# A change to a kernel

A Trainium2 kernel in Tile. Each change is traced through the code before it is run; then its result is given, and at the end why.

## The inputs

The reference program's inputs, by name, type and shape:

~~~text
x: float32 [8, 64, 128, 128]
L0_conv_w1: float32 [32, 64, 3, 3]
L0_conv_b1: float32 [32]
L0_conv_w2: float32 [9, 32, 1, 1]
L0_conv_b2: float32 [9]
L1_conv_norm1_w: float32 [64]
L1_conv_norm1_b: float32 [64]
L1_conv_norm2_w: float32 [64]
L1_conv_norm2_b: float32 [64]
L1_conv_pe_norm_w: float32 [64]
L1_conv_pe_norm_b: float32 [64]
L1_conv_m_norm_w: float32 [2, 64]
L1_conv_in_proj_w: float32 [2, 256, 64]
L1_conv_conv_w: float32 [2, 2, 128, 4]
L1_conv_conv_b: float32 [2, 2, 128]
L1_conv_xproj_w: float32 [2, 2, 36, 128]
L1_conv_dtproj_w: float32 [2, 2, 128, 4]
L1_conv_dtproj_b: float32 [2, 2, 128]
L1_conv_A_log: float32 [2, 2, 128, 16]
L1_conv_Dp: float32 [2, 2, 128]
L1_conv_outproj_w: float32 [2, 64, 128]
L1_conv_normf_w: float32 [64]
L1_conv_resconv_w: float32 [64, 64, 3, 3]
L1_conv_resconv_b: float32 [64]
L1_conv_dw1_w: float32 [64, 64, 1, 1]
L1_conv_dw1_b: float32 [64]
L1_conv_dw2_w: float32 [64, 1, 3, 3]
L1_conv_dw2_b: float32 [64]
L1_conv_ffn_in_w: float32 [340, 64, 1, 1]
L1_conv_ffn_dw_w: float32 [340, 1, 3, 3]
L1_conv_ffn_out_w: float32 [64, 170, 1, 1]
~~~

## The kernel

This version passes the check below. Parts that the changes do not touch are left out, as marked.

~~~python
from contextlib import ExitStack
import concourse.bass as bass
import concourse.tile as tile
from concourse import mybir
from concourse.masks import make_identity
from concourse._compat import with_exitstack
F32 = mybir.dt.float32
BF16 = mybir.dt.bfloat16
AF = mybir.ActivationFunctionType
ALU = mybir.AluOpType
AX = mybir.AxisListType
PSUM = bass.MemoryType.PSUM
P = 128
C = 64
HALF = 64
W = 128
ROWS = 4
N = ROWS * W
NCH = HALF // ROWS
DI = 128
DS = 16
DTR = 4
KC = 4
DEPTH = 2
HID = 170
REST_HID = HID - P
EPS = 1e-5
T = 1024
NT = 2 * NCH * N // T
PAD = KC - 1
G = 4
U = G * G
PW = W + 2
FEED, SCAN, MID, PROD, EXP, DECAY, REST = range(7)
IMAGE = 4 * NT * U
# ... lines 36 to 42 stand in the diff
    ((2, 0), (3, 0), (0, 0), (1, 0), (0, 1), (1, 1), (2, 1), (3, 1)),
)
@with_exitstack
def kernel_body(ctx: ExitStack, tc: tile.TileContext, a: dict, out: bass.AP):
    nc = tc.nc
    x = a["x"]
    B = x.shape[0]
    def logs_and_exps():
        nc.scalar.preload_act_table_set("natural_log_exp_and_others")
    def row(v):
        return v.rearrange("(c o) -> c o", o=1)
    wp = ctx.enter_context(tc.tile_pool(name="weights", bufs=1))
    def const(shape, name, dt=F32):
        return wp.tile(shape, dt, tag=name, name=name)
    dramp = ctx.enter_context(tc.tile_pool(name="spill", bufs=1, space=bass.MemoryType.DRAM))
    def dram(shape, name):
        return dramp.tile(shape, F32, tag=name, name=name + "_dram")
    def image(name):
        return dram([C, PW * PW + PW], name)
    def pixels(img):
        return img[:, 0 : PW * PW].rearrange("c (r w) -> c r w", w=PW)
    def clear(img, lo=0, hi=PW + 1):
        nc.sync.dma_start(
# ... lines 66 to 71 stand in the diff
        r = W // NCH
        nc.sync.dma_start(pixels(x_img)[:, 1 + r * i : 1 + r * i + r, 1 : W + 1], x[b, :, r * i : r * i + r, :])
    zero = const([C, PW], "zero")
    nc.vector.memset(zero, 0.0)
    ident = const([P, P], "ident")
    make_identity(nc, ident)
    identb = const([P, P], "identb", BF16)
# ... lines 79 to 105 left out
    wts = [const([65, N], f"wt{i}", BF16) for i in range(2)]
# ... lines 107 to 109 left out
    b1 = const([64, 1], "b1")
    w2v = const([65, 18], "w2v")
    w2a = const([64, 18], "w2a")
    hv = const([65, N], "hv")
    nc.vector.memset(hv[64:65, :], 1.0)
    wx = const([P, DEPTH, 2, 2, DI], "wx")
    wz = const([P, DEPTH, DI], "wz")
    wdt = const([P, DEPTH, 2, DI], "wdt")
    wbc = const([P, DEPTH, 2, 32], "wbc")
    wo = const([P, DEPTH, 2, 2, C], "wo")
    nc.gpsimd.memset(wo, 0.0)
    a_neg = const([P, DEPTH, 2, G, G], "a_neg")
    cbias = const([P, DEPTH, 2], "cbias")
    dtb = const([P, DEPTH, 2], "dtb")
    dskip = const([P, DEPTH, 2, DI], "dskip")
    vec = {}
# ... lines 126 to 136 stand in the diff
        v = t[:, 0 : 6 * 32].rearrange("p (i r m) -> p i r m", i=2, m=32)
        return v[:, 0], v[:, 1], t[:, 6 * 32 : FRONT_W]
    def mix_weights(t):
        v = t[:, 0:MIX_W].rearrange("p (w i r m) -> p w i r m", w=2, i=2, m=C)
        return [(v[:, w, 0], v[:, w, 1]) for w in range(2)]
    def ffn_weights(t):
        v = t[:, 0 : 18 * P].rearrange("p (i r g m) -> p i r g m", i=2, r=3, m=P)
        o = 18 * P + 2 * C
        return v[:, 0], v[:, 1], t[:, o - 2 * C : o - C], t[:, o - C : o], t[0:C, o : o + P], t[:, o + P : FFN_W]
    with tc.tile_pool(name="wspill", bufs=1) as fp, tc.tile_pool(name="wprep", bufs=2) as pp, \
            tc.tile_pool(name="wps", bufs=4, space=PSUM) as pps:
        with tc.manual_schedule():
            wt = [fp.tile([P, n], F32, tag=f"w{i}", name=f"w{i}") for i, n in enumerate((FRONT_W, MIX_W, FFN_W))]
            w1_pair, w1_last, dw1 = front_weights(wt[0])
            (dw2_pair, dw2_last), (wres_pair, wres_last) = mix_weights(wt[1])
            wpair, wlast, wout_a, wout_b, win_b, wtap_b = ffn_weights(wt[2])
            def twice(src, n, m, k=1):
                t = pp.tile([n, k, 2, m], F32, tag=f"twice{k * m}", name="twice")
                nc.vector.tensor_copy(t[:, :, 0, :], src.rearrange("n (m k) -> n k m", k=k))
                nc.scalar.copy(t[:, :, 1, :], src.rearrange("n (m k) -> n k m", k=k))
                return t.rearrange("n k h m -> n k (h m)")
            def turned(lhsT, rhs, m, n):
                t = pps.tile([P, N], F32, tag="wps", name="turned")
                nc.tensor.matmul(t[0:m, 0:n], lhsT, rhs, start=True, stop=True)
                return t
            def to_blocks(dst, t, k, n):
                half = dst.shape[1] // 2
                nc.vector.tensor_copy(dst[0:k, 0:n], t[0:k, 0:n])
                nc.scalar.copy(dst[k : 2 * k, half : half + n], t[k : 2 * k, 0:n])
            def by_taps(rows, taps, n, k):
                m = rows.shape[1]
                t = pp.tile([P, k, m], F32, tag=f"taps{k}", name="taps")
                nc.vector.tensor_tensor(
                    t[0:n], rows.rearrange("n (o m) -> n o m", o=1).to_broadcast([n, k, m]),
                    taps.rearrange("n (k o) -> n k o", o=1).to_broadcast([n, k, m]), ALU.mult,
                )
                return t[0:n]
# ... lines 174 to 205 stand in the diff
                nc.gpsimd.memset(t, 0.0)
            nc.gpsimd.memset(w2a, 0.0)
            nc.gpsimd.memset(w2v[0:64, :], 0.0)
            w1t = twice(w1n, 32, C, 9)
            resv = twice(resn, C, C, 9)
            for k in range(9):
                i, j = divmod(k, 3)
                t1 = turned(w1t[:, k, :], ident[0:32, 0:32], P, 32)
                tr = turned(resv[:, k, :], ident[0:C, 0:C], P, C)
                if j < 2:
                    lo = slice(C * j, C * j + C)
                    nc.vector.tensor_copy(w1_pair[lo, i, :], t1[lo, 0:32])
                    nc.scalar.copy(wres_pair[lo, i, :], tr[lo, 0:C])
                    nc.vector.tensor_scalar(dw2_pair[lo, i, :], ident[lo, lo], dw2n[lo, k : k + 1], None, ALU.mult)
                else:
                    nc.vector.tensor_copy(w1_last[:, i, :], t1[:, 0:32])
                    nc.scalar.copy(wres_last[:, i, :], tr[:, 0:C])
                    nc.vector.tensor_scalar(dw2_last[:, i, :], both, dw2n[:, k : k + 1], None, ALU.mult)
            to_blocks(w2a, turned(twice(w2n, 9, 32)[:, 0, :], ident[0:9, 0:9], 64, 9), 32, 9)
# ... lines 225 to 230 stand in the diff
                nc.scalar.copy(wout_b[C * h : C * h + REST_HID, :], t[0:REST_HID, 0:C])
            for (g, c0, r0, n), fn, fdn in parts:
                if g == 2:
                    nc.scalar.copy(win_b[:, c0 : c0 + n], turned(fn[0:n, :], ident[0:n, 0:n], C, n)[0:C, 0:n])
                    for h in range(2):
                        k0 = 9 * (c0 > 0)
                        nc.sync.dma_start(wtap_b[C * h : C * h + n, k0 : k0 + 9], fd[r0 : r0 + n, :])
                fn2 = by_taps(twice(fn[0:n, :], n, C)[:, 0, :], fdn[0:n, :], n, 9)
                for k in range(9):
                    i, j = divmod(k, 3)
                    t = turned(fn2[:, k, :], ident[0:n, 0:n], P, n)
                    if j < 2:
                        lo = C * j
# ... lines 244 to 251 stand in the diff
                negmask.rearrange("p (n o) -> p n o", o=1), ident.rearrange("p (d n) -> p n d", n=G), AX.X, ALU.add
            )
            nc.vector.tensor_scalar(negmask, negmask, -1.0, None, ALU.mult)
            for g in range(G):
                nc.vector.tensor_copy(
                    sel_d[:, g, :].rearrange("k (d n) -> k d n", n=G),
# ... lines 258 to 302 stand in the diff
                        m = pp.tile([P, G, G], F32, tag="am", name="am")
                        nc.vector.tensor_tensor(
                            m, t[:, 0:DS].rearrange("p (j n) -> p j n", n=G),
                            negmask.rearrange("p (o n) -> p o n", o=1).to_broadcast([P, G, G]), ALU.mult,
                        )
# ... lines 308 to 317 stand in the diff
    h1_dram = dram([NT, P, N], "h1")
    hn0_dram = [dram([C, NT * T + 2 * PAD], f"hn0{i}") for i in range(2)]
    hn1_dram = dram([C, NT * T + 2 * PAD], "hn1")
    x2_dram = dram([NCH, P, N], "x2")
    yf_dram = dram([NT, DI, T], "yf")
    for t in (*hn0_dram, hn1_dram):
# ... lines 324 to 328 left out
    def at(time, phase, fn, *args):
        steps.setdefault((time, phase), []).append((fn, args))
    inp = ctx.enter_context(tc.tile_pool(name="in", bufs=2))
    wk = ctx.enter_context(tc.tile_pool(name="wk", bufs=2))
    sd = ctx.enter_context(tc.tile_pool(name="between", bufs=3, space=bass.MemoryType.DRAM))
    pw = ctx.enter_context(tc.tile_pool(name="ps_w", bufs=1, space=PSUM))
    py = ctx.enter_context(tc.tile_pool(name="ps_y", bufs=1, space=PSUM))
    pm = ctx.enter_context(tc.tile_pool(name="ps_mm", bufs=1, space=PSUM))
    pb = ctx.enter_context(tc.tile_pool(name="ps_bg", bufs=1, space=PSUM))
    pa = ctx.enter_context(tc.tile_pool(name="ps_acc", bufs=1, space=PSUM))
    turn = [0]
    def w_tile(name):
        turn[0] ^= 1
        return pw.tile([P, T], F32, tag=f"w{turn[0]}", name=name)
    def mm_tile(name):
        return pm.tile([P, N], F32, tag="mm", name=name)
    def bg_tile(name):
# ... lines 346 to 351 stand in the diff
        return wk.tile([P, N], F32, tag="tmp", name=name, bufs=11)
    def window(img, name):
        return inp.tile([P, ROWS + 2, PW], F32, tag="win", name=name, bufs=4)
    def load_shifted(dst, img, c, h):
        for i in range(2):
            lo = PW * first_row(c, h) + i
            nc.sync.dma_start(
                dst[C * i : C * i + C].rearrange("p r w -> p (r w)"), img[:, lo : lo + (ROWS + 2) * PW]
            )
    def two_halves(outs, pair, last, wins, part, start=True, stop=True):
# ... lines 362 to 365 left out
        for h, o in enumerate(outs):
            rows, lo = slice(C * h, C * h + C), 2 - h
            nc.tensor.matmul(
                o, last[rows, part, :], wins[h][rows, part : part + ROWS, lo : W + lo],
                start=False, stop=stop and part == 2,
            )
    def load_window(dst, img, c):
        for h in range(2):
            lo = PW * first_row(c, h)
            nc.sync.dma_start(
                dst[C * h : C * h + C].rearrange("p r w -> p (r w)"), img[:, lo : lo + (ROWS + 2) * PW]
# ... lines 377 to 382 left out
    class Norm:
        def means(self, ps, sq):
            self.mp = ps("ms")
            for w in range(ROWS):
                nc.tensor.matmul(
                    self.mp[:, 2 * w : 2 * w + 2], sq[:, W * w : W * w + W], half_mean, start=True, stop=True
                )
        def means_out(self):
            self.r = wk.tile([P, 2 * ROWS], F32, tag="r", name="r", bufs=4)
            nc.scalar.activation(self.r, self.mp[:, 0 : 2 * ROWS], AF.Ln, bias=eps)
            nc.scalar.activation(self.r, self.r, AF.Exp, scale=-0.5)
        def spread(self, ps):
            self.rb = ps("rb")
# ... lines 396 to 403 left out
    def load_weights(i):
        Bg.weights = inp.tile([P, FFN_W], F32, tag="bgw", name="bgw", bufs=1)
        nc.sync.dma_start(Bg.weights[:, 0 : w_dram[i].shape[1]], w_dram[i])
    class Front:
        def __init__(self, b, c):
            self.b, self.c, self.p = b, c, b % 2
            self.n1, self.n2, self.n3 = Norm(), Norm(), Norm()
            self.t, self.wbk, self.alone = {}, {}, False
        def load_xa(self):
            self.xa = [window(x_img, "xa") for h in range(2)]
            for h in range(2):
                load_shifted(self.xa[h], x_img, self.c, h)
        def load_xb(self):
            self.xb = window(x_img, "xb")
            load_window(self.xb, x_img, self.c)
        def hidden(self, i):
# ... lines 420 to 423 left out
        def hidden_out(self):
# ... lines 425 to 427 left out
        def logits(self):
# ... lines 429 to 433 left out
        def less_max(self):
            shape = [P, 2 * ROWS, 9]
            lp = self.lp[:, 0 : 18 * ROWS].rearrange("p (g k) -> p g k", k=9)
            mx = wk.tile([P, 2 * ROWS, 1], F32, tag="mx", name="mx", bufs=1)
            nc.vector.tensor_reduce(mx, lp, AX.X, ALU.max)
            self.lg = wk.tile(shape, F32, tag="lg", name="lg", bufs=1)
            nc.vector.tensor_tensor(self.lg, lp, mx.to_broadcast(shape), ALU.subtract)
        def exps(self):
            nc.scalar.activation(self.lg, self.lg, AF.Exp)
        def sums(self):
            self.sm = wk.tile([P, 2 * ROWS, 1], F32, tag="sm", name="sm", bufs=1)
            nc.vector.tensor_reduce(self.sm, self.lg, AX.X, ALU.add)
            nc.vector.reciprocal(self.sm, self.sm)
        def softmax(self):
            nc.gpsimd.tensor_tensor(self.lg, self.lg, self.sm.to_broadcast([P, 2 * ROWS, 9]), ALU.mult)
            self.sp = wk.tile([P, ROWS, 3, 18], BF16, tag="sp", name="sp", bufs=1)
        def piece(self, i):
            nc.scalar.copy(self.sp[:, :, i, :], self.lg.rearrange("p (r h) k -> p r (h k)", h=2))
        def less_piece(self, i):
            lg = self.lg.rearrange("p (r h) k -> p r (h k)", h=2)
            nc.gpsimd.tensor_tensor(lg, lg, self.sp[:, :, i, :], ALU.subtract)
        def turn(self):
# ... lines 456 to 458 left out
        def turned(self):
            self.wt = wts[self.c % 2]
            nc.scalar.copy(self.wt[0:54, :], self.tp.rearrange("p r w -> p (r w)"))
        def weight(self, k):
            if not self.alone:
                self.wb = bg_tile("wb")
            else:
                if k % 2 == 0:
                    self.wbs = w_tile("wb")
                self.wb = self.wbs[:, N * (k % 2) : N * (k % 2) + N]
            self.wbk[k] = self.wb
            nc.tensor.matmul(self.wb, sel_k[:, k].rearrange("k h c -> k (h c)"), self.wt, start=True, stop=True)
        def weighted(self, k):
            self.t[k] = tmp("t")
            nc.vector.tensor_tensor(as_rows(self.t[k]), tap(self.xb, k), as_rows(self.wbk.pop(k)), ALU.mult)
        def gather(self, k):
            if self.alone and k == 0:
                self.x1 = self.t.pop(k)
            elif self.alone:
                nc.vector.tensor_tensor(self.x1, self.x1, self.t.pop(k), ALU.add)
            if self.alone:
                return
            if k == 0:
                self.acc = acc_tile("acc")
            nc.tensor.matmul(self.acc, ident, self.t.pop(k), start=(k == 0), stop=(k == 8))
        def filtered(self):
            if not self.alone:
                self.x1 = tmp("x1")
                nc.scalar.copy(self.x1, self.acc)
        def store_x1(self):
            nc.sync.dma_start(x1_dram[self.p][self.c], self.x1)
        def centered(self, ps, src):
            self.cp = ps("cp")
            nc.tensor.matmul(self.cp, center, getattr(self, src), start=True, stop=True)
        def centered_out(self):
            self.hc, self.sq = tmp("hc"), tmp("sq")
            nc.scalar.activation(self.sq, self.cp, AF.Square)
            nc.scalar.copy(self.hc, self.cp)
        def scaled(self, norm):
            nc.vector.tensor_tensor(self.hc, self.hc, norm.rb, ALU.mult)
# ... lines 499 to 507 stand in the diff
            nc.scalar.activation(self.dwt, self.dp, AF.Identity, bias=vec["dw1_b"])
        def store_rows(self, img, t):
            for h in range(2):
                r0 = 1 + first_row(self.c, h)
                nc.sync.dma_start(
                    pixels(img)[:, r0 : r0 + ROWS, 1 : W + 1], as_rows(getattr(self, t)[C * h : C * h + C, :])
                )
        def second_norm(self):
            self.h0, self.sq = self.hc, tmp("sq")
            nc.scalar.activation(self.h0, self.h0, AF.Identity, bias=vec["pe_norm_b"], scale=vec["pe_norm_w"])
            nc.scalar.activation(self.sq, self.h0, AF.Square)
        def store_h(self):
            nc.sync.dma_start(h0_dram[self.p][self.c], self.h0)
        def third_norm(self):
            self.hn = tmp("hn")
            nc.vector.tensor_tensor(self.hn, self.h0, self.n3.rb, ALU.mult)
        def store_hn(self):
            for h in range(2):
                lo = PAD + N * (2 * self.c + h)
                nc.sync.dma_start(hn0_dram[self.p][:, lo : lo + N], self.hn[C * h : C * h + C, :])
# ... lines 528 to 534 stand in the diff
            at(b + 5, DECAY, self.hidden_out)
            at(b + 21, REST, self.logits)
            at(b + 23, DECAY, self.less_max)
            at(b + 23, DECAY, self.exps)
            at(b + 25, MID, self.sums)
            at(b + 25, REST, self.softmax)
            for i in range(3):
                at(b + 26 + 2 * i, DECAY, self.piece, i)
                if i < 2:
                    at(b + 27 + 2 * i, REST, self.less_piece, i)
            at(b + 31, REST, self.turn)
            at(b + 32, DECAY, self.turned)
            at(a + 6, REST, self.load_xb)
            for k in range(9):
                t = a + k + (k >= 3)
                at(t + 11, DECAY, self.weight, k)
                at(t + 12, MID, self.weighted, k)
                at(t + 13, REST, self.gather, k)
            at(a + 23, DECAY, self.filtered)
            at(a + 23, REST, self.store_x1)
            at(a + 23, REST, self.centered, acc_tile, "x1")
            at(a + 24, DECAY, self.centered_out)
            at(a + 25, REST, lambda: n1.means(bg_tile, self.sq))
            at(a + 26, DECAY, n1.means_out)
            at(a + 27, REST, n1.spread, bg_tile)
            at(a + 29, MID, self.scaled, n1)
            at(a + 29, DECAY, self.first_norm)
            at(a + 30, REST, self.pointwise)
            at(a + 31, DECAY, self.pointwise_out)
            at(a + 31, REST, self.store_rows, dw_img[self.p], "dwt")
            at(a + 31, REST, self.centered, acc_tile, "xn")
            at(a + 32, DECAY, self.centered_out)
            at(a + 33, REST, lambda: n2.means(acc_tile, self.sq))
            at(a + 34, DECAY, n2.means_out)
            at(a + 35, REST, n2.spread, acc_tile)
            at(a + 37, MID, self.scaled, n2)
            at(a + 37, DECAY, self.second_norm)
            at(a + 37, REST, self.store_h)
            at(a + 38, REST, lambda: n3.means(bg_tile, self.sq))
            at(a + 39, DECAY, n3.means_out)
            end = a + (49 if self.c < NCH - 1 else 43)
# ... lines 576 to 587 stand in the diff
                setattr(self, name, [])
            getattr(self, name).append(window(img, name))
            load_shifted(getattr(self, name)[h], img, self.c, h)
        def conv(self, which, win, i):
            pair, last = mix_weights(Bg.weights)[which]
            if i == 0:
                self.cv = acc_tile("cv")
            outs = [self.cv[C * h : C * h + C, :] for h in range(2)]
            two_halves(outs, pair, last, getattr(self, win), i, stop=(which == 0))
        def branch_out(self):
            self.dwv = tmp("dwv")
            nc.scalar.activation(self.dwv, self.cv, AF.Identity, bias=vec["dw2_b"])
# ... lines 600 to 604 left out
        def load_x1(self):
            self.x1 = tmp("x1")
            nc.sync.dma_start(self.x1, x1_dram[self.p][self.c])
        def times(self):
            nc.vector.scalar_tensor_tensor(self.dwv, self.cv, vec["resconv_b"], self.dwv, ALU.add, ALU.mult)
        def plus(self):
            nc.gpsimd.tensor_tensor(self.x1, self.x1, self.dwv, ALU.add)
        def store_x2(self):
            nc.sync.dma_start(x2_dram[self.c], self.x1)
        def norm(self):
            nc.scalar.activation(self.hc, self.hc, AF.Identity, bias=vec["norm2_b"], scale=vec["norm2_w"])
        def plan(self, a):
            n1 = self.n1
            for h in range(2):
                at(a - 6 + h, REST, self.load_conv, dw_img[self.p], "dww", h)
                at(a - 4 + h, REST, self.load_conv, xm_img, "xmw", h)
            at(a - 1, REST, self.load_h)
            for i in range(3):
                at(a + i, REST, self.conv, 0, "dww", i)
                at(a + 3 + i, REST, self.conv, 1, "xmw", i)
            at(a + 3, DECAY, self.branch_out)
            at(a + 2, REST, self.load_x1)
            at(a + 5, REST, self.add_h)
            at(a + 8, MID, self.times)
            at(a + 8, REST, self.plus)
            at(a + 10, REST, self.store_x2)
            at(a + 10, REST, self.centered, bg_tile, "x1")
            at(a + 11, DECAY, self.centered_out)
            at(a + 12, REST, lambda: n1.means(bg_tile, self.sq))
            at(a + 13, DECAY, n1.means_out)
            at(a + 14, REST, n1.spread, bg_tile)
            at(a + 16, MID, self.scaled, n1)
            at(a + 16, DECAY, self.norm)
            at(a + 16, REST, self.store_rows, xn_img, "hc")
    def plan_mix(b, a, step):
        at(a - 4, REST, load_weights, 1)
        for c in range(NCH):
            Mix(b, c).plan(a + step * c)
    class Ffn:
        def __init__(self, b, c):
            self.b, self.c, self.alone = b, c, b == B - 1
            self.win, self.ga = {}, {}
        def load(self, h):
            if not self.alone:
                self.win[h] = window(xn_img, "fw")
            else:
                if h == 0:
                    self.fw = wk.tile([P, 2, T], F32, tag="bu", name="fw", bufs=4)
                self.win[h] = self.fw[:, h, 0 : (ROWS + 2) * PW].rearrange("p (r w) -> p r w", w=PW)
            load_shifted(self.win[h], xn_img, self.c, h)
        def conv(self, g, part):
# ... lines 656 to 676 left out
            for i in ((), (), (0,), (1, 2))[part]:
                for o, h, m in outs:
                    rows, lo = slice(C * h, C * h + C), 2 - h
# ... lines 680 to 683 left out
        def before_taps(self):
            _, _, _, _, win_b, _ = ffn_weights(Bg.weights)
            self.banks = [acc_tile("f1"), bg_tile("f1"), mm_tile("f1"), py.tile([P, N], F32, tag="y", name="f1")]
            for i, bank in enumerate(self.banks):
                lo = C * (i < 2)
                for h in range(2):
                    r0 = 3 * (i % 2)
# ... lines 691 to 733 left out
        def project(self):
            _, _, wout_a, wout_b, _, _ = ffn_weights(Bg.weights)
            self.op = bg_tile("fo")
# ... lines 737 to 739 left out
            for h in range(2):
                rows = slice(C * h, C * h + REST_HID)
                nc.tensor.matmul(o[h], wout_b[rows, :], self.gt[rows, :], start=False, stop=self.alone)
            if not self.alone:
                nc.tensor.matmul(self.op, ident, self.o, start=False, stop=True)
        def add(self):
            if self.alone:
# ... lines 747 to 749 left out
        def store(self):
            for h in range(2):
                r0 = first_row(self.c, h)
                nc.sync.dma_start(
                    out[self.b, :, r0 : r0 + ROWS, :].rearrange("c r w -> c (r w)"), self.o[C * h : C * h + C, :]
                )
        def plan(self, a):
            early = 12 if self.alone else 0
            at(a - 4 - early, REST, self.load, 0)
            at(a - 3 - early, REST, self.load, 1)
            if self.alone:
                at(a - 6, REST, self.before_taps)
                at(a - 5, DECAY, self.before_taps_out)
                at(a - 5, REST, self.taps, 0)
                at(a - 2, REST, self.taps, 1)
                groups = ((0, 0, self.first_out, 2), (3, 1, self.times, 6))
                gelus, out = 3, 9
            else:
                groups = ((0, 0, self.first_out, 5), (6, 2, None, 0), (14, 1, self.times, 20))
                gelus, out = GELU, 20
            for t, g, end, to in groups:
                for i in range(4):
                    at(a + t + (0 if self.alone else i), REST, self.conv, g, i)
                for h in range(2 if end else 0):
                    at(a + to, MID if end == self.times else DECAY, end, h)
            at(a + gelus, REST, self.gelus)
            at(a + gelus + 2, MID, self.rest_times)
            at(a + out - 5, REST, self.load_x2)
            at(a + out, REST, self.project)
            at(a + out + 2, DECAY, self.add)
            at(a + out + 2, REST, self.store)
    def plan_ffn(b, a, step):
        at(a - (10 if step == LAST_FFN_STEP else 4), REST, load_weights, 2)
        for c in range(NCH):
            Ffn(b, c).plan(a + step * c)
    gelu_times = {IMAGE * b + FFN_AT + FFN_STEP * c + GELU for b in range(B - 1) for c in range(NCH)}
# ... lines 786 to 790 left out
    halves = [slice(0, N), slice(N, T)]
    class Chunk:
        def __init__(self, i):
            self.b, self.l, self.d, self.t, self.second = order[i]
            self.i, self.t0 = i, U * i
            self.first = i % NT == 0
            self.pairs = PAIRS[i % 2]
# ... lines 798 to 804 stand in the diff
            self.norm = Norm()
        def load_hn(self):
            lo = T * self.t + (PAD if self.d else 0)
            hn = hn1_dram if self.l else hn0_dram[self.b % 2]
            self.hn2 = inp.tile([P, T + 2], F32, tag="hn2", name="hn2", bufs=1)
            for i in range(2):
# ... lines 811 to 813 left out
        def conv(self, h):
            if h == 0:
                self.xc = inp.tile([P, T], F32, tag="xc", name="xc", bufs=3)
            s = halves[h]
            self.xp = getattr(self, "xp", []) + [mm_tile("xp")]
# ... lines 819 to 823 left out
        def conv_out(self, h):
            nc.scalar.activation(
                self.xc[:, halves[h]], self.xp[h], AF.Identity, bias=cbias[:, self.l, self.d : self.d + 1]
            )
        def gate(self, h):
            rows, off = (slice(0, C), 0) if self.d else (slice(C, P), PAD - 1)
            self.zp = getattr(self, "zp", []) + [mm_tile("zp")]
            for i, s in enumerate(halves):
                nc.tensor.matmul(
                    self.zp[h][C * i : C * i + C, :], wz[rows, self.l, C * h : C * h + C],
                    self.hn2[rows, s.start + off : s.stop + off], start=True, stop=True,
# ... lines 835 to 844 left out
        def store_gate(self):
            self.gt_d = sd.tile([DI, T], F32, tag="gate", name="gate_dram", bufs=4)
# ... lines 847 to 851 left out
        def step(self, h):
            self.dp = getattr(self, "dp", []) + [mm_tile("dp")]
            nc.tensor.matmul(
                self.dp[h], wdt[:, self.l, self.d, :], self.xc[:, halves[h]], start=True, stop=True
            )
        def step_out(self, h):
            if h == 0:
                self.dt = stage("dt")
            nc.scalar.activation(
                self.dt[:, halves[h]], self.dp[h], AF.Identity, bias=dtb[:, self.l, self.d : self.d + 1]
# ... lines 862 to 866 left out
        def bc(self):
            self.bcp = mm_tile("bcp")
# ... lines 869 to 889 left out
        def load_channels(self, what, gp):
            src = {"dup": "du_d", "dtp": "dt_d"}[what]
            dst = inp.tile([P, 2, T], F32, tag=what, name=what, bufs=2)
# ... lines 893 to 898 left out
        def load_states(self, what, jp):
            lo = 2 * G * jp + (DS if what == "cp" else 0)
            dst = inp.tile([P, 2, T], F32, tag=f"{what}{jp}", name=what, bufs=1)
# ... lines 902 to 912 left out
        def over_pair(self, what, k):
            j = self.pairs[k][0]
            src = getattr(self, what)[j // 2][:, j % 2, :]
# ... lines 916 to 1004 left out
        def store_h(self):
# ... lines 1006 to 1012 left out
        def weighted(self):
            nc.scalar.activation(self.hn, self.hn, AF.Copy, scale=vec["normf_w"])
        def store_hn(self):
            for i in range(2):
                src = self.hn[C * i : C * i + C, :]
# ... lines 1018 to 1020 left out
                else:
                    r0 = 1 + 2 * ROWS * self.t + ROWS * i
                    nc.sync.dma_start(pixels(xm_img)[:, r0 : r0 + ROWS, 1 : W + 1], as_rows(src))
        def plan(self):
            b = self.t0 - 2 * U
            def feed(t, fn, *args):
                if self.beside_front:
                    at(t, FEED, fn, *args)
                else:
                    at(t - 1, REST, fn, *args)
            at(b + 3, REST, self.load_hn)
            for h in range(2):
                feed(b + 7 + h, self.conv, h)
                at(b + 7 + h, DECAY, self.conv_out, h)
                if self.second:
                    feed(b + 9 + h, self.gate, h)
                    at(b + 9 + h, DECAY, self.gate_out, h)
                feed(b + 14 + h, self.step, h)
                at(b + 14 + h, DECAY, self.step_out, h)
# ... lines 1040 to 1043 left out
            b = self.t0
            feed(b - 16, self.bc)
            at(b - 16, DECAY, self.bc_out)
# ... lines 1047 to 1066 left out
            for h in range(2):
# ... lines 1068 to 1071 left out
                if self.second:
                    at(b + 8 * h + 11, MID, self.y_out, h)
                else:
                    at(b + 8 * h + 11, DECAY, self.y_out, h)
# ... lines 1076 to 1082 left out
            at(b + 6, DECAY, self.residual)
            at(b + 6, DECAY, self.square)
            if self.l == 0:
                at(b + 7, REST, self.store_h)
            feed(b + 12, lambda: n.means(mm_tile, self.sq))
            at(b + 13, DECAY, n.means_out)
            feed(b + 17, n.spread, mm_tile)
            at(b + 19, MID, self.normed)
            if self.l:
                at(b + 20, DECAY, self.weighted)
            at(b + 20, REST, self.store_hn)
    chunks = [Chunk(i) for i in range(len(order))]
# ... lines 1095 to 1102 stand in the diff
                at(t + step * i, REST, clear, img, lo, hi)
    for b in range(B):
        a, last = IMAGE * b, b == B - 1
        plan_front(b, a - IMAGE + FRONT_AT if b else FIRST_FRONT_AT)
        plan_mix(b, a + (LAST_MIX_AT if last else MIX_AT), LAST_MIX_STEP if last else MIX_STEP)
        plan_ffn(b, a + (LAST_FFN_AT if last else FFN_AT), LAST_FFN_STEP if last else FFN_STEP)
    with tc.manual_schedule():
        for key in sorted(steps):
            for fn, args in steps[key]:
                fn(*args)
_INS = [
    "x", "L0_conv_w1", "L0_conv_b1", "L0_conv_w2", "L0_conv_b2", "L1_conv_norm1_w", "L1_conv_norm1_b",
    "L1_conv_norm2_w", "L1_conv_norm2_b", "L1_conv_pe_norm_w", "L1_conv_pe_norm_b", "L1_conv_m_norm_w",
    "L1_conv_in_proj_w", "L1_conv_conv_w", "L1_conv_conv_b", "L1_conv_xproj_w", "L1_conv_dtproj_w",
    "L1_conv_dtproj_b", "L1_conv_A_log", "L1_conv_Dp", "L1_conv_outproj_w", "L1_conv_normf_w",
    "L1_conv_resconv_w", "L1_conv_resconv_b", "L1_conv_dw1_w", "L1_conv_dw1_b", "L1_conv_dw2_w",
    "L1_conv_dw2_b", "L1_conv_ffn_in_w", "L1_conv_ffn_dw_w", "L1_conv_ffn_out_w",
]
def kernel(**inputs):
# ... lines 1122 to 1127 left out
    for name in _INS:
        v = _np.ascontiguousarray(inputs[name])
        arrays[f"in_{name}"] = v
        args[name] = nc.dram_tensor(f"in_{name}", v.shape, mybir.dt.from_np(v.dtype), kind="ExternalInput").ap()
    out = nc.dram_tensor("out_0", arrays["in_x"].shape, F32, kind="ExternalOutput").ap()
# ... lines 1133 to 1136 left out
~~~

## The check

Each version is built for the chip and then run in the instruction-level simulator with its race detector on. The run must end, and the outputs must be finite and agree with the reference within bounds. A version can fail by a data race, a semaphore race, a deadlock, NaN or inf, wrong values, a read of memory that it has not written, or a refusal by the build. The simulator fills memory that was never written with NaN and refuses most reads of bytes that still belong to an earlier tile. Tile gives a tile its slot at its first write; tiles of one tag take their slots in the order in which the code first writes them, while other ready work may be reordered; a deadlock over slots is found when the kernel is built.

## Change 1, to the kernel above

~~~diff
--- before.py
+++ after.py
@@ -36,7 +36,7 @@
 FRONT_STEP, MIX_STEP, FFN_STEP = 24, 13, 24
 FRONT_AT, MIX_AT, FFN_AT = 593, 990, 1202
 SILU, SOFTPLUS, GELU = 11, 18, 11
-FIRST_FRONT_AT = -199
+ALONE, ALONE_STEP, FIRST_FRONT_AT = 8, 12, -3
 LAST_MIX_STEP, LAST_MIX_AT, LAST_FFN_STEP, LAST_FFN_AT = 16, 826, 8, 1084
 PAIRS = (
     ((0, 0), (1, 0), (2, 0), (3, 0), (2, 1), (3, 1), (0, 1), (1, 1)),
@@ -66,6 +66,7 @@
             img.rearrange("c (r w) -> c r w", w=PW)[:, lo:hi],
             zero.rearrange("c (o w) -> c o w", o=1).to_broadcast([C, hi - lo, PW]),
         )
+    rows = -(-(PW + 1) // NCH)
     x_img, xm_img, xn_img = image("x"), image("xm"), image("xn")
     dw_img = [image(f"dw{i}") for i in range(2)]
     def copy_x(b, i):
@@ -126,11 +127,6 @@
     for name in ("norm1_w", "norm1_b", "norm2_w", "norm2_b", "pe_norm_w", "pe_norm_b", "normf_w",
                  "resconv_b", "dw1_b", "dw2_b"):
         vec[name] = const([P, 1], "v_" + name)
-        for h in range(2):
-            nc.sync.dma_start(vec[name][h * C : (h + 1) * C, :], row(a["L1_conv_" + name]))
-    for h in range(2):
-        nc.sync.dma_start(b1[h * 32 : (h + 1) * 32, :], row(a["L0_conv_b1"]))
-        nc.sync.dma_start(w2v[64:65, 9 * h : 9 * h + 9], a["L0_conv_b2"].rearrange("(o k) -> o k", o=1))
     FRONT_W, MIX_W, FFN_W = 6 * 32 + P, 12 * C, 18 * P + 2 * C + P + 2 * 9
     w_dram = [dram([P, n], f"w{i}") for i, n in enumerate((FRONT_W, MIX_W, FFN_W))]
     def front_weights(t):
@@ -174,32 +170,65 @@
             logs_and_exps()
             w1n = pp.tile([32, C * 9], F32, tag="w1n", name="w1n")
             nc.sync.dma_start(w1n, a["L0_conv_w1"].rearrange("o c i j -> o (c i j)"))
-            resn = pp.tile([C, C * 9], F32, tag="resn", name="resn")
-            nc.sync.dma_start(resn, a["L1_conv_resconv_w"].rearrange("o c i j -> o (c i j)"))
-            dw2n = pp.tile([P, 9], F32, tag="dw2n", name="dw2n")
-            for h in range(2):
-                nc.sync.dma_start(
-                    dw2n[h * C : (h + 1) * C, :], a["L1_conv_dw2_w"].rearrange("c o i j -> c (o i j)")
-                )
             w2n = pp.tile([9, 32], F32, tag="w2n", name="w2n")
             nc.sync.dma_start(w2n, a["L0_conv_w2"].rearrange("o c i j -> o (c i j)"))
             dw1n = pp.tile([C, C], F32, tag="dw1n", name="dw1n")
             nc.sync.dma_start(dw1n, a["L1_conv_dw1_w"].rearrange("o c i j -> o (c i j)"))
+            resn = pp.tile([C, C * 9], F32, tag="resn", name="resn")
+            nc.sync.dma_start(resn, a["L1_conv_resconv_w"].rearrange("o c i j -> o (c i j)"))
+            dw2n = pp.tile([P, 9], F32, tag="dw2n", name="dw2n")
+            for h in range(2):
+                nc.sync.dma_start(
+                    dw2n[h * C : (h + 1) * C, :], a["L1_conv_dw2_w"].rearrange("c o i j -> c (o i j)")
+                )
             outn = pp.tile([C, HID], F32, tag="outn", name="outn")
-            nc.sync.dma_start(outn, a["L1_conv_ffn_out_w"].rearrange("o c i j -> o (c i j)"))
+            nc.scalar.dma_start(outn, a["L1_conv_ffn_out_w"].rearrange("o c i j -> o (c i j)"))
             fw = a["L1_conv_ffn_in_w"].rearrange("o c i j -> o (c i j)")
             fd = a["L1_conv_ffn_dw_w"].rearrange("o c i j -> o (c i j)")
             parts = []
             for part in ((0, 0, 0, P), (1, 0, HID, P), (2, 0, HID + P, REST_HID), (2, C, P, REST_HID)):
                 _, _, r0, n = part
                 fn = pp.tile([P, C], F32, tag="fn", name="fn", bufs=4)
-                nc.sync.dma_start(fn[0:n, :], fw[r0 : r0 + n, :])
+                nc.scalar.dma_start(fn[0:n, :], fw[r0 : r0 + n, :])
                 fdn = pp.tile([P, 9], F32, tag="fdn", name="fdn", bufs=4)
-                nc.sync.dma_start(fdn[0:n, :], fd[r0 : r0 + n, :])
+                nc.scalar.dma_start(fdn[0:n, :], fd[r0 : r0 + n, :])
                 parts.append((part, fn, fdn))
-            clear(x_img)
-            for i in range(NCH):
-                copy_x(0, i)
+            def small(shape, name, src, n=2):
+                t = pp.tile(shape, F32, tag=name, name=name, bufs=n)
+                nc.sync.dma_start(t, src)
+                return t
+            nws, inxs, inzs, ons, dirs = [], [], [], [], []
+            for l in range(DEPTH):
+                nw = pp.tile([P, 1], F32, tag="nw", name="nw")
+                for h in range(2):
+                    nc.sync.dma_start(nw[h * C : (h + 1) * C, :], row(a["L1_conv_m_norm_w"][l]))
+                nws.append(nw)
+                inxs.append(small([DI, C], "inx", a["L1_conv_in_proj_w"][l, 0:DI, :]))
+                inzs.append(small([DI, C], "inz", a["L1_conv_in_proj_w"][l, DI : 2 * DI, :]))
+                ons.append(small([C, DI], "on", a["L1_conv_outproj_w"][l]))
+                for d in range(2):
+                    dirs.append((
+                        small([DI, KC], "cw", a["L1_conv_conv_w"][l, d], 4),
+                        small([DTR, DI], "xdt", a["L1_conv_xproj_w"][l, d, 0:DTR, :], 4),
+                        small([2 * DS, DI], "xbc", a["L1_conv_xproj_w"][l, d, DTR : DTR + 2 * DS, :], 4),
+                        small([DI, DTR], "dtn", a["L1_conv_dtproj_w"][l, d], 4),
+                        small([DI, DS], "al", a["L1_conv_A_log"][l, d], 4),
+                        small([DI, 1], "dp", row(a["L1_conv_Dp"][l, d]), 4),
+                    ))
+                    nc.sync.dma_start(cbias[:, l, d : d + 1], row(a["L1_conv_conv_b"][l, d]))
+                    nc.sync.dma_start(dtb[:, l, d : d + 1], row(a["L1_conv_dtproj_b"][l, d]))
+            for h in range(2):
+                nc.sync.dma_start(b1[h * 32 : (h + 1) * 32, :], row(a["L0_conv_b1"]))
+                nc.sync.dma_start(w2v[64:65, 9 * h : 9 * h + 9], a["L0_conv_b2"].rearrange("(o k) -> o k", o=1))
+            for name in vec:
+                for h in range(2):
+                    nc.sync.dma_start(vec[name][h * C : (h + 1) * C, :], row(a["L1_conv_" + name]))
+            clear(x_img, 0, rows)
+            for i in range(1, NCH):
+                if rows * i < PW + 1:
+                    clear(x_img, rows * i, min(rows * i + rows, PW + 1))
+                copy_x(0, i - 1)
+            copy_x(0, NCH - 1)
             both = pp.tile([P, C], F32, tag="both", name="both", bufs=1)
             nc.vector.tensor_tensor(both, ident[:, 0:C], ident[:, C:P], ALU.add)
             for t in wt:
@@ -225,6 +254,7 @@
             nc.vector.tensor_scalar(w2v[0:64, :], w2a, 0.6, None, ALU.mult)
             nc.vector.tensor_scalar(w2a, w2a, 0.4, None, ALU.mult)
             to_blocks(dw1, turned(twice(dw1n, C, C)[:, 0, :], ident[0:C, 0:C], P, C), C, C)
+            nc.sync.dma_start(w_dram[0], wt[0])
             nc.scalar.copy(wout_a, turned(outn[:, 0:P], ident[0:C, 0:C], P, C)[:, 0:C])
             t = turned(outn[:, P:HID], ident[0:C, 0:C], REST_HID, C)
             for h in range(2):
@@ -244,8 +274,8 @@
                         nc.vector.tensor_copy(wpair[lo : lo + C, i, g, c0 : c0 + n], t[lo : lo + C, 0:n])
                     else:
                         nc.scalar.copy(wlast[:, i, g, c0 : c0 + n], t[:, 0:n])
-            for src, dst in zip(wt, w_dram):
-                nc.sync.dma_start(dst, src)
+            for i in (1, 2):
+                nc.sync.dma_start(w_dram[i], wt[i])
             sel_d = fp.tile([P, G, P], F32, tag="sel_d", name="sel_d")
             negmask = fp.tile([P, G], F32, tag="negmask", name="negmask")
             nc.vector.tensor_reduce(
@@ -258,45 +288,28 @@
                     ident[:, 32 * g : 32 * g + 32].rearrange("k (d o) -> k d o", o=1).to_broadcast([P, 32, G]),
                 )
             for l in range(DEPTH):
-                nw = pp.tile([P, 1], F32, tag="nw", name="nw")
-                for h in range(2):
-                    nc.sync.dma_start(nw[h * C : (h + 1) * C, :], row(a["L1_conv_m_norm_w"][l]))
-                inx = pp.tile([DI, C], F32, tag="inx", name="inx")
-                nc.sync.dma_start(inx, a["L1_conv_in_proj_w"][l, 0:DI, :])
-                inz = pp.tile([DI, C], F32, tag="inz", name="inz")
-                nc.sync.dma_start(inz, a["L1_conv_in_proj_w"][l, DI : 2 * DI, :])
+                nw, inx, inz, on = nws[l], inxs[l], inzs[l], ons[l]
                 inx2 = twice(inx, DI, C)[:, 0, :]
                 t = turned(twice(inz, DI, C)[:, 0, :], ident, P, DI)
                 nc.vector.tensor_scalar(wz[:, l, :], t[:, 0:DI], nw, None, ALU.mult)
-                on = pp.tile([C, DI], F32, tag="on", name="on")
-                nc.sync.dma_start(on, a["L1_conv_outproj_w"][l])
                 for g in range(2):
                     to_blocks(
                         wo[:, l, g].rearrange("p i c -> p (i c)"),
                         turned(twice(on[:, C * g : C * g + C], C, C)[:, 0, :], ident[0:C, 0:C], P, C), C, C,
                     )
                 for d in range(2):
-                    cw = pp.tile([DI, KC], F32, tag="cw", name="cw")
-                    nc.sync.dma_start(cw, a["L1_conv_conv_w"][l, d])
+                    cw, xdt, xbc, dtn, al, dp = dirs[2 * l + d]
                     taps = by_taps(inx2, cw, DI, KC)
                     for j in range(KC):
                         t = turned(taps[:, j, :], ident, P, DI)
                         at = j if d == 0 else KC - 1 - j
                         lo = slice(C * (at % 2), C * (at % 2) + C)
                         nc.vector.tensor_scalar(wx[lo, l, d, at // 2, :], t[lo, 0:DI], nw[lo], None, ALU.mult)
-                    xdt = pp.tile([DTR, DI], F32, tag="xdt", name="xdt")
-                    nc.sync.dma_start(xdt, a["L1_conv_xproj_w"][l, d, 0:DTR, :])
-                    xbc = pp.tile([2 * DS, DI], F32, tag="xbc", name="xbc")
-                    nc.sync.dma_start(xbc, a["L1_conv_xproj_w"][l, d, DTR : DTR + 2 * DS, :])
                     t = turned(xbc, ident[0:32, 0:32], DI, 32)
                     nc.scalar.copy(wbc[:, l, d, :], t[:, 0:32])
-                    dtn = pp.tile([DI, DTR], F32, tag="dtn", name="dtn")
-                    nc.sync.dma_start(dtn, a["L1_conv_dtproj_w"][l, d])
                     dtt = pp.tile([DTR, DI], F32, tag="dtt", name="dtt")
                     nc.scalar.copy(dtt, turned(dtn, ident, DTR, DI)[0:DTR, 0:DI])
                     nc.scalar.copy(wdt[:, l, d, :], turned(xdt, dtt, DI, DI)[:, 0:DI])
-                    al = pp.tile([DI, DS], F32, tag="al", name="al")
-                    nc.sync.dma_start(al, a["L1_conv_A_log"][l, d])
                     nc.scalar.activation(al, al, AF.Exp)
                     for g in range(G):
                         t = turned(sel_d[:, g, :], al, P, DS)
@@ -308,10 +321,6 @@
                         nc.vector.tensor_reduce(
                             a_neg[:, l, d, g, :].rearrange("p (j o) -> p j o", o=1), m, AX.X, ALU.add
                         )
-                    nc.sync.dma_start(cbias[:, l, d : d + 1], row(a["L1_conv_conv_b"][l, d]))
-                    nc.sync.dma_start(dtb[:, l, d : d + 1], row(a["L1_conv_dtproj_b"][l, d]))
-                    dp = pp.tile([DI, 1], F32, tag="dp", name="dp")
-                    nc.sync.dma_start(dp, row(a["L1_conv_Dp"][l, d]))
                     nc.vector.tensor_scalar(dskip[:, l, d, :], ident, dp, None, ALU.mult)
     x1_dram = [dram([NCH, P, N], f"x1{i}") for i in range(2)]
     h0_dram = [dram([NT, P, N], f"h0{i}") for i in range(2)]
@@ -346,6 +355,8 @@
         return pb.tile([P, N], F32, tag="bg", name=name)
     def acc_tile(name):
         return pa.tile([P, N], F32, tag="acc", name=name)
+    def y_tile(name):
+        return py.tile([P, N], F32, tag="y", name=name)
     def stage(name):
         return wk.tile([P, T], F32, tag="stage", name=name, bufs=2)
     def tmp(name):
@@ -499,9 +510,9 @@
         def first_norm(self):
             self.xn = self.hc
             nc.scalar.activation(self.xn, self.xn, AF.Identity, bias=vec["norm1_b"], scale=vec["norm1_w"])
-        def pointwise(self):
+        def pointwise(self, ps=acc_tile):
             _, _, dw1 = front_weights(Bg.weights)
-            self.dp = acc_tile("dwp")
+            self.dp = ps("dwp")
             nc.tensor.matmul(self.dp, dw1, self.xn, start=True, stop=True)
         def pointwise_out(self):
             self.dwt = tmp("dwt")
@@ -528,7 +539,6 @@
         def plan(self, a):
             n1, n2, n3 = self.n1, self.n2, self.n3
             b = a - FRONT_STEP
-            self.alone = a + FRONT_STEP < -2
             at(b - 5, REST, self.load_xa)
             for i in range(3):
                 at(b + 1 + i, REST, self.hidden, i)
@@ -576,12 +586,65 @@
             at(end - 2, REST, n3.spread, bg_tile)
             at(end, MID, self.third_norm)
             at(end, REST, self.store_hn)
+        def plan_alone(self, a):
+            n1, n2, n3 = self.n1, self.n2, self.n3
+            b = a - FRONT_STEP
+            self.alone = True
+            at(b - 5, REST, self.load_xa)
+            for i in range(3):
+                at(b + 1 + i, REST, self.hidden, i)
+            at(b + 5, DECAY, self.hidden_out)
+            at(b + 12, REST, self.logits)
+            at(b + 14, DECAY, self.less_max)
+            at(b + 14, DECAY, self.exps)
+            at(b + 16, MID, self.sums)
+            at(b + 16, REST, self.softmax)
+            for i in range(3):
+                at(b + 17 + 2 * i, DECAY, self.piece, i)
+                if i < 2:
+                    at(b + 18 + 2 * i, REST, self.less_piece, i)
+            at(b + 22, REST, self.turn)
+            at(b + 23, DECAY, self.turned)
+            at(a + 6, REST, self.load_xb)
+            for k in range(9):
+                t = a + k + (k >= 3)
+                at(t + 11, DECAY, self.weight, k)
+                at(t + 12, MID, self.weighted, k)
+                at(t + 13, REST, self.gather, k)
+            at(a + 23, REST, self.store_x1)
+            at(a + 23, REST, self.centered, mm_tile, "x1")
+            at(a + 24, DECAY, self.centered_out)
+            at(a + 25, REST, lambda: n1.means(mm_tile, self.sq))
+            at(a + 26, DECAY, n1.means_out)
+            at(a + 27, REST, n1.spread, mm_tile)
+            at(a + 29, MID, self.scaled, n1)
+            at(a + 29, DECAY, self.first_norm)
+            bank = y_tile if a + 37 < 3 else acc_tile
+            at(a + 30, REST, self.pointwise, bank)
+            at(a + 31, DECAY, self.pointwise_out)
+            at(a + 31, REST, self.store_rows, dw_img[self.p], "dwt")
+            at(a + 31, REST, self.centered, bank, "xn")
+            at(a + 32, DECAY, self.centered_out)
+            at(a + 33, REST, lambda: n2.means(bank, self.sq))
+            at(a + 34, DECAY, n2.means_out)
+            at(a + 35, REST, n2.spread, bank)
+            at(a + 37, MID, self.scaled, n2)
+            at(a + 37, DECAY, self.second_norm)
+            at(a + 37, REST, self.store_h)
+            at(a + 38, REST, lambda: n3.means(bg_tile, self.sq))
+            at(a + 39, DECAY, n3.means_out)
+            at(a + 41, REST, n3.spread, bg_tile)
+            at(a + 43, MID, self.third_norm)
+            at(a + 43, REST, self.store_hn)
     def plan_front(b, a):
         for i in range(NCH if b else 0):
             at(a - FRONT_STEP - 24 + i, REST, copy_x, b, i)
-        at(a - FRONT_STEP - 3, REST, load_weights, 0)
+        at(a - FRONT_STEP - 3 - (0 if b else (ALONE + 1) * ALONE_STEP), REST, load_weights, 0)
         for c in range(NCH):
-            Front(b, c).plan(a + FRONT_STEP * c)
+            if b or c >= ALONE:
+                Front(b, c).plan(a + FRONT_STEP * (c - (0 if b else ALONE)))
+            else:
+                Front(b, c).plan_alone(a - FRONT_STEP + ALONE_STEP * (c + 1 - ALONE))
     class Mix(Front):
         def load_conv(self, img, name, h):
             if h == 0:
@@ -798,7 +861,7 @@
             r, last = self.t0 % IMAGE, self.b == B - 1
             self.beside_front = (
                 FRONT_AT - FRONT_STEP <= r < FRONT_AT + NCH * FRONT_STEP + 16 and not last
-            ) or self.t0 < FIRST_FRONT_AT + NCH * FRONT_STEP + 16
+            ) or self.t0 < FIRST_FRONT_AT + (NCH - ALONE) * FRONT_STEP + 16
             self.prev = None
             self.bus, self.hss, self.ws = {}, {}, {}
             self.dup, self.dtp, self.bp, self.cp, self.yv = {}, {}, {}, {}, {}
@@ -1095,8 +1158,7 @@
     for i, c in enumerate(chunks):
         c.prev = chunks[i - 1] if i else None
         c.plan()
-    rows = -(-(PW + 1) // NCH)
-    for t, step, img in ((FIRST_FRONT_AT - 20, 2, dw_img[0]), (64, 8, xm_img), (192, 8, xn_img), (320, 8, dw_img[1])):
+    for t, step, img in ((FIRST_FRONT_AT - ALONE * ALONE_STEP - 20, 2, dw_img[0]), (64, 8, xm_img), (192, 8, xn_img), (320, 8, dw_img[1])):
         for i in range(NCH):
             lo, hi = rows * i, min(rows * i + rows, PW + 1)
             if lo < hi:
~~~

### Trace

1. Hunks in order.
 - Constants: `ALONE, ALONE_STEP, FIRST_FRONT_AT = 8, 12, -3`, formerly -199.
 - `rows` is moved up, before its first use.
 - The `vec`, `b1` and `w2v` loads move into the weight block.
 - Small weight loads are gathered at the top through `small`, in pool `wprep`, tags `inx`, `inz`, `on` (2 slots) and `cw`, `xdt`, `xbc`, `dtn`, `al`, `dp` (4 slots). Some loads go to the scalar queue.
 - The clear of `x_img` is split and interleaved with `copy_x`.
 - `w_dram[0]` is written earlier.
 - New `y_tile` (pool `ps_y`, tag `y`); `pointwise` takes a bank argument.
 - `plan` no longer sets `alone`. The new `plan_alone` uses `mm_tile` for `centered` and `n1`.
 - `plan_front` splits at c = 8; `beside_front` and the `dw_img[0]` clear time change.

2. Sizes. NCH = 64/4 = 16, N = 512, NT = 16, U = 16, IMAGE = 1024, PW = 130, and `rows` = ceil(131/16) = 9.

3. Does a split clear wipe pixels already copied? Trip i = 1 clears rows 9 to 17 and copies block 0 into rows 1 to 8. Trip i = 8 clears 72 to 80 and copies block 7 into 57 to 64. Trip i = 14 clears 126 to 130 and copies block 13, rows 105 to 112. Trip 15 clears nothing and copies block 14; the last line copies block 15, rows 121 to 128. Every clear from `rows * i` lies above all rows copied before it, and all 131 rows are cleared. Nothing is lost.

4. Do the gathered loads run out of slots? `nw`, `inx`, `inz` and `on` take DEPTH = 2 tiles in 2 slots. `cw` to `dp` take 2 × 2 = 4 tiles in 4 slots. All are written before any is consumed, and the counts fit exactly. The reader unpacks `dirs[2 * l + d]`, in the same order as the append. The in-place `nc.scalar.activation(al, al, AF.Exp)` touches each `al` once. `vec` is filled by `const` before `for name in vec`. The readers of `b1` and `w2v` are in later phases, and the other accesses to `w2v` in this block are to rows 0:64 only, while its load goes to row 64. The added bytes are a few KiB in a pool closed before `in` and `wk`.

5. `nc.sync.dma_start(w_dram[0], wt[0])` follows the taps loop and `to_blocks(dw1, ...)`, the last printed writer of `wt[0]`. The Trainium skill's DMA page says that two DMAs are ordered only by a semaphore wait; here the builder tracks the tile and its DRAM tile, so the order is supplied.

6. Front times for image 0. For c < 8, a = -27 + 12(c - 7): c = 0 gives -111, c = 5 gives -51, c = 6 gives -39, c = 7 gives -27. For c = 8, a = -3; for c = 15, a = 165.
 - Weights load at -3 - 27 - 108 = -138; the first `hidden` is at -111 - 24 + 1 = -134. In order.
 - The `dw_img[0]` clears run from -119 to -91; the first `store_rows` is at -111 + 31 = -80. In order.
 - Assuming image 0 starts with the forward sweep (`order` is left out), chunk i loads at 16i - 29. Front 0 stores at -68 against -29; front 8 at 46 against 99; front 15 at 208 against 211. In order.
 - `beside_front` limit: -3 + 192 + 16 = 205, formerly 201. With `t0` a multiple of 16, both admit up to 192, so the set is unchanged.

7. Bank `y`: `y_tile if a + 37 < 3` picks it for c ≤ 6. Front 6 holds it from time -9 to the `scaled` at -2. The first `y_out` of chunk 0 is at 11; its first matmuls are on left-out lines. Front 7 has a + 37 = 10 and takes `acc` from 3 to (10, MID), and front 8's first accumulating `gather` is at (10, REST). No overlap shows there.

8. Bank `mm`: `pm` has `bufs=1` and tag `mm`, so one tile is alive at a time. Users in chunks that are not `second`: `feed(b + 7 + h, self.conv, h)`, then `feed(b + 14 + h, self.step, h)`, then `feed(b - 16, self.bc)` with b = t0, each read at DECAY of the same time. With `beside_front` true, `feed` places them at FEED, phase 0. For chunk 0, b = -32: conv at -25 and -24, step at -18 and -17, bc at -16. For chunk 1: conv at -9 and -8, step at -2 and -1, bc at 0.

9. New users in `plan_alone`: `centered` is written at (a+23, REST) and read at (a+24, DECAY). `means` is written at (a+25, REST) and read at (a+26, DECAY). `spread` is written at (a+27, REST) and read by `scaled` at (a+29, MID). REST is phase 6, so a tile written at REST of t lives across FEED of t+1. Does a chunk feed fall inside?
 - Front 6, a = -39: -16 to -15, -14 to -13, -12 to -10. Chunk 0's bc at (-16, FEED) is read at (-16, DECAY), before `centered`. Chunk 1's conv starts at -9. Clear.
 - Front 5, a = -51: `means` is written at (-26, REST) and read at (-25, DECAY). Chunk 0's `conv(0)` calls `mm_tile("xp")` at (-25, FEED), between the two. Overlap.
 - Front 7, a = -27: `means` is written at (-2, REST) and read at (-1, DECAY). Chunk 1's `step(1)` writes `mm` at (-1, FEED). Overlap.

10. Does the order resolve by itself at -25? The steps are emitted inside `tc.manual_schedule()` in sorted key order. The first write of `xp` on TensorE must wait until front 5's `mp` is released, and `mp` is released only after `nc.scalar.activation(self.r, self.mp[...], AF.Ln, bias=eps)` on ScalarE. Within key (-25, DECAY), chunk entries stand first, because every `c.plan()` runs before `plan_front`. So ScalarE has `conv_out(0)`, which reads `xp[0]`, ahead of `means_out`. The Trainium skill's PSUM page describes the ScalarE queue as strict FIFO. `conv(0)` waits for `means_out`, `means_out` stands behind `conv_out(0)`, and `conv_out(0)` waits for `conv(0)`. The cycle closes.

11. Is it new? The removed path called `centered` with `acc_tile` and `n1.means` with `bg_tile`, so fronts never held `mm`. Chunk 0 has `t0` = 0 < 205, so the FEED placement holds. The left-out lines of `conv` may hide matmul operands, but `mm_tile("xp")` is printed.

12. Weighing. The setup rewrite and the DRAM orders hold. The single `mm` slot is requested at (-25, FEED) while front 5's `mp` still awaits its reader later in the program, and again at (-1, FEED). Both are fixed by integers and do not depend on timing. The forecast is a slot deadlock on tag `mm`, found at build.

Verdict before the run: it deadlocks (chance of passing: 6 in 100).

### Result

The version deadlocked.

~~~text
DeadlockException: Deadlock detected!
Tile xp_1939 (needed by I-1940, InstMatmult from kernel.py::883) is waiting for a slot of tag 'mm' of pool 'ps_mm' (bufs=1); all of that tag's slots are held by ms_1928.
If the tiles on a line above must be live at the same time, raise bufs= for their tag or give some of them another tag.
  line 1195, in kernel: with _tile.TileContext(nc) as tc:
~~~

## Trying a fix

Steps 9 and 10 found it: `ms_1928`, front 5's `n1.means`, holds `mm` when `xp_1939` wants it at (-25, FEED). Front 7 repeats it at -1. Likewise front 7's `n3.spread`, at 14 to 16, meets front 8's `weight` 5 and 6 on `bg`.

~~~diff
--- before.py
+++ after.py
@@ -615,5 +615,5 @@
             at(a + 23, REST, self.centered, mm_tile, "x1")
             at(a + 24, DECAY, self.centered_out)
-            at(a + 25, REST, lambda: n1.means(mm_tile, self.sq))
+            at(a + 25, REST, lambda: n1.means(y_tile, self.sq))
             at(a + 26, DECAY, n1.means_out)
             at(a + 27, REST, n1.spread, mm_tile)
@@ -634,7 +634,8 @@
             at(a + 38, REST, lambda: n3.means(bg_tile, self.sq))
             at(a + 39, DECAY, n3.means_out)
-            at(a + 41, REST, n3.spread, bg_tile)
-            at(a + 43, MID, self.third_norm)
-            at(a + 43, REST, self.store_hn)
+            end = a + (49 if self.c == ALONE - 1 else 43)
+            at(end - 2, REST, n3.spread, bg_tile)
+            at(end, MID, self.third_norm)
+            at(end, REST, self.store_hn)
     def plan_front(b, a):
         for i in range(NCH if b else 0):
~~~

Each front's `means` takes `y` at (a+25, REST), after its predecessor's `scaled` at (a+25, MID), and frees it before `pointwise`. Front 7 leaves `y` at -1, likely before chunk 0 needs it. Its late `spread` runs from 20 to 22, as in `plan`, and its store stays ahead of chunk 7's load at 83. No slot is added. Left-out users of `y`, `bg`, `acc` or the `w` tiles remain the risk, but passing is likelier than not. Chance of passing: 80 in 100.

The patched version passed the check.

The run confirms that the patched version builds and passes; it was not run on a chip. The patch cures the slot deadlock and keeps the change. By the printed lines, fronts 5 and 7 alone needed the move to `y`, so moving only their `means` would be another place to mend; that was not run. The `end` hunk, which delays front 7's `n3.spread` by six time steps, was not tested alone. That `y` is free until -1 rests on left-out lines.

## Why change 1 failed

The rule comes from the code and the message: a tag with `bufs=1` gives its slot to the next tile only after the last use of the present one. When that use stands, on an engine whose order `tc.manual_schedule()` fixes, behind work that needs the next tile, nothing can move. Before the change, these lines were protected because `centered` took `acc_tile` and `n1.means` and `n1.spread` took `bg_tile`, so they did not share `mm` with the chunks.

On a chip. The build stops while the instructions are being ordered, so no program exists and nothing reaches a chip.

The trace in hindsight. The forecast was right. Steps 9 and 10 decided it, and they hold: the overlap at -25, then the ScalarE order that closes the cycle. Step 11's "fronts never held `mm`" rests on left-out lines, since the bodies of `hidden` and `logits` are not printed. Step 7 also leaves the `y` matmuls of chunk 0 unseen, and step 6 assumes a forward `order`. The overlap of front 7 at -1 was not reported, because the build stopped at the first deadlock. The patched version does not have it. The trace never lists tag `bg`, and so misses the overlap of front 7's `n3.spread` with front 8's `weight` calls. No run shown tells whether that overlap, or the one at -1, would fail alone.

To carry over. When a change moves work onto a tag under a hand-written schedule, list each tile's first-write and last-use key for every iteration beside the tag's other users. Where more tiles overlap than `bufs` allows, check whether the use that frees a slot stands, in its engine's order, behind work that needs the waiting tile; at a shared key, look at the order in which the steps were added.
